# A change to a kernel

A Trainium2 kernel in raw Bass. Each change is traced through the code before it is run; then its result is given, and at the end why.

## The inputs

From the reference program:

~~~python
kernel_name = 'mk_xattn_ffn_d2_seqx_r2_54a787'
~~~

The reference program's inputs, by name, type and shape:

~~~text
x: float32 [2, 2048, 512]
ctx_1024: float32 [2, 128, 512]
itok_BxS_0_511: int32 [2, 2048]
L0_xattn_Wq: float32 [512, 512]
L0_xattn_Wkv: float32 [1024, 512]
L0_xattn_Wo: float32 [512, 512]
L0_ffn_rhs: float32 [512, 512]
L1_xattn_in_proj_weight: float32 [1536, 512]
L1_xattn_in_proj_bias: float32 [1536]
L1_xattn_out_w: float32 [512, 512]
L1_xattn_out_b: float32 [512]
L1_ffn_w_switch: float32 [512, 8]
L1_ffn_b_switch: float32 [8]
L1_ffn_w1: float32 [8, 512, 2048]
L1_ffn_b1: float32 [8, 2048]
L1_ffn_w2: float32 [8, 2048, 512]
L1_ffn_b2: float32 [8, 512]
~~~

## The kernel

This version passes the check below. Parts that the changes do not touch are left out, as marked.

~~~python
import numpy as np
import concourse.bass as bass
from concourse import mybir
from contextlib import ExitStack
P = 128
B, S, D = 2, 2048, 512
T = B * S
KEYS = 128
H, HD = 16, 32
KC = D // P
HPC = H // KC
SUP = 512
NSUB = SUP // P
NSUP = T // SUP
NSUP_B = NSUP // B
NT = T // P
E, F = 8, 2048
CAP = T // 2 // E
RT = CAP // P
# ... lines 20 to 22 left out
ROW = D + 4
# ... lines 24 to 30 left out
NS = 2 * NSUP
RING = 6
def build(nc, x, ctxT, segT, seg, wq0, wkv0, wo0, rhs, wqkv1, bq1, bk1, bv1, wo1, bo1,
          wsw, bsw, w1, b1, w2, b2, out):
    fp32, bf16, f32r = mybir.dt.float32, mybir.dt.bfloat16, mybir.dt.float32r
    i32, u32 = mybir.dt.int32, mybir.dt.uint32
    ALU, ACT, AX = mybir.AluOpType, mybir.ActivationFunctionType, mybir.AxisListType
    x2_dram = nc.dram_tensor("x2_scratch", [T, D], fp32, kind="Internal").ap()
    slots_dram = nc.dram_tensor("slots_scratch", [E * CAP, ROW], fp32, kind="Internal").ap()
# ... lines 40 to 43 left out
    slot_tiles = slots_dram.rearrange("(n p) d -> n p d", p=P)
    ctx = ExitStack()
    with ctx:
# ... lines 47 to 50 left out
        def sb(name, shape, dt):
            return attn.enter_context(nc.sbuf_tensor(name, shape, dt))
        def sem(name):
            return ctx.enter_context(nc.semaphore(name))
# ... lines 55 to 70 left out
        inv = sb("inv", [P, SUP], fp32)
# ... lines 72 to 102 left out
        t_moments, t_mean_var = sb("t_moments", [P, NSUB, 6], fp32), sb("t_mean_var", [P, NSUB, 2], fp32)
        t_var_eps, t_rstd = sb("t_var_eps", [P, NSUB], fp32), sb("t_rstd", [P, NSUB], fp32)
# ... lines 105 to 115 left out
        pick = sb("pick", [P, E], fp32)
        logits, expl = sb("logits", [P, NSUB, E], fp32), sb("expl", [P, NSUB, E], fp32)
        top8, top_at = sb("top8", [P, NSUB, 8], fp32), sb("top_at", [P, NSUB, 8], u32)
        route, psum_e, pmax, scale_t = (sb("route", [P, NSUB], fp32), sb("psum_e", [P, NSUB], fp32),
                                        sb("pmax", [P, NSUB], fp32), sb("scale_t", [P, NSUB], fp32))
        lane8 = sb("lane8", [P, E], fp32)
        onehot = sb("onehot", [P, NSUB, E], bf16)
# ... lines 123 to 129 stand in the diff
        bv_sb = rscale
        bo_sb = zrow[:, 0:D]
        wk_stage = (probs[:, :, :], xn[:, :, :])
# ... lines 133 to 138 left out
        LAST = NS - 1
        def raw_of(s, m):
            if s == LAST and m >= KC // 2:
                return c_raw_last[:, m - KC // 2, :]
            return c_raw[:, (KC * s + m) % RING, :]
        def c_of(s):
            return (c_full, cT_hi, cT_lo) if s < LAST else (c_full_last, qT_lo, qT_hi)
        def xn_of(s):
            return probs if s == LAST - 1 else xn
        def xs_of(s):
            return xs0 if s < NSUP or (s - NSUP) % 2 else xs1
# ... lines 150 to 152 left out
        def mb(name, shape, dt):
            return moe.enter_context(nc.sbuf_tensor(name, shape, dt))
        NR = NU
        w1_raw = mb("w1_raw", [P, NR, KC, UF], fp32)
        w2_raw = mb("w2_raw", [P, NR, UC, D], fp32)
        w2_hi, w2_lo = mb("w2_hi", [P, 2, UC, D], f32r), mb("w2_lo", [P, 2, UC, D], f32r)
        tT_hi, tT_lo = mb("tT_hi", [P, KC, CAP], f32r), mb("tT_lo", [P, KC, CAP], f32r)
        hid = mb("hid", [P, 2, UC, CAP], fp32)
# ... lines 161 to 173 stand in the diff
        hT_bank, y_bank, tt_bank = (banks[0:2], banks[6:8]), banks[2:4], banks[4:6]
        def out_bank(s, j):
            return st_bank[0] if (s, j) in ((LAST - 1, 2), (LAST, 1), (LAST, 3)) else o_bank
        def rt_bank(s, j):
            if s >= LAST - 1:
                return st_bank[1 + j % 2]
            return (o_bank, pv_bank if s < LAST - 2 else q_bank)[j % 2]
        def log_bank(s):
            return o_bank if s < LAST - 2 else pv_bank if s == LAST - 1 else q_bank
        def counts(s):
# ... lines 184 to 189 stand in the diff
            return (st_bank[j], (pv_bank, q_bank, st_bank[2], st_bank[3])[j])[m == KC - 1]
        ld_w = {n: sem("ld_" + n) for n in
                ("ctx", "wk0", "wv0", "wk1", "wv1", "wq0", "wo0", "wq1", "wo1", "rhs", "small", "bv", "bo")}
        consts_ready, pool_step, dve_step = sem("consts_ready"), sem("pool_step"), sem("dve_step")
        bias_scaled, dve_consts, met = sem("bias_scaled"), sem("dve_consts"), sem("met")
# ... lines 195 to 210 left out
        st_done, exp_done = sem("st_done"), sem("exp_done")
        pv_done, craw_done, sum_done = sem("pv_done"), sem("craw_done"), sem("sum_done")
        inv_done, inv_store, invb_load = sem("inv_done"), sem("inv_store"), sem("invb_load")
        c_mul, c_hi_done, c_lo_done = sem("c_mul"), sem("c_hi_done"), sem("c_lo_done")
        o_done, res_done, xb_biased = sem("o_done"), sem("res_done"), sem("xb_biased")
# ... lines 216 to 220 left out
        rt_done, rt_evac, r_log, r_log_evac, r_lt, r_lt_evac = (
            sem("rt_done"), sem("rt_evac"), sem("r_log"), sem("r_log_evac"), sem("r_lt"), sem("r_lt_evac"))
# ... lines 223 to 235 stand in the diff
        SMALL = [(seg_col[:, :], segT), (bq_sb[:, :], bq1), (bk_sb[:, :], bk1),
                 (wsw_sb[:, :, 0:E], wsw.rearrange("(k p) n -> p k n", p=P)), (bsw_sb[0:E, :], bsw), (b1_sb[:, :], b1)]
# ... lines 238 to 240 left out
        SLOTS_ALL = 16 * NT
        def layer(s):
            return s // NSUP
# ... lines 244 to 253 left out
        def wait(e, s, v):
            if not isinstance(v, int) or v > 0:
                e.wait_ge(s, v)
        def wait_apart(e, s, v):
            wait(e, s, v)
            e.sem_inc(met, 1)
# ... lines 260 to 267 left out
        def _(sp):
            def load(dst, src, s):
                sp.dma_start(dst, src).then_inc(s, 16)
            def chunked(w):
                return w.rearrange("(k p) n -> p k n", p=P)
            def load_x(s, j, dst, sems):
                if layer(s) == 1:
                    sp.wait_ge(x2_store[j], 16 * (s - NSUP + 1))
                load(dst[:, j, :], (x_tiles, x2_tiles)[layer(s)][NSUB * (s % NSUP) + j, :, :], sems[j])
# ... lines 277 to 285 left out
            sp.wait_ge(consts_ready, 4)
            for dst, src in SMALL:
                load(dst, src, ld_w["small"])
            for j in range(NSUB):
                sp.wait_ge(xT_done, j + 1)
                load_x(1, j, xa, xa_load)
            load(wk_stage[1], chunked(wqkv1[:, D:2 * D]), ld_w["wk1"])
            load(wv_stage[1], chunked(wqkv1[:, 2 * D:3 * D]), ld_w["wv1"])
            load(bv_sb[:, :], bv1.to_broadcast([P, D]), ld_w["bv"])
            w1_u = w1.rearrange("e (k p) (u f) -> e u p k f", p=P, u=NU)
            w2_u = w2.rearrange("e (u c p) d -> e u p c d", p=P, u=NU)
# ... lines 297 to 303 stand in the diff
                    load(tok[:, r, :], slot_tiles[RT * e + r, :, :], tok_load)
                load(b2_sb[:, :], b2[bass.ds(e, 1), :].to_broadcast([P, D]), b2_load)
            def w1_load(e, u):
                load(w1_raw[:, u, :, :], w1_u[e, u, :, :, :], w_load[0][u])
            def w2_load(e, u):
                load(w2_raw[:, u, :, :], w2_u[e, u, :, :, :], w_load[1][u])
            def unit_loads(e, u):
                wait(sp, w_lo_done[0], NU * (e - 1) + u + 1)
                w1_load(e, u)
                wait(sp, w_lo_done[1], NU * (e - 1) + u + 1)
# ... lines 314 to 320 left out
                result_loads(e)
            def inverse_rows(s):
# ... lines 323 to 332 stand in the diff
            def bias_rows(s, j):
                sp.wait_ge(res_done, NSUB * (s - 1) + j + 1)
                load_x(s, j, xb, xb_load)
            def plain_rows(s, j):
                n = NSUB * (s - NSUP) + j
                sp.wait_ge(r_plain, n + 1)
                load(out_tiles[n, :, :], xn_of(s)[:, j, :], plain_store if s < LAST - 1 else plain_late)
            for i in range(-2, NS - 1):
                F, X, O, TT = i + 1, i + 2, i - 1, i - 2
# ... lines 342 to 344 left out
                if X > 1 and real(X):
                    for j in range(NSUB):
                        sp.wait_ge(xT_done, NSUB * (X - 1) + j + 1)
                        load_x(X, j, xa, xa_load)
                if 0 < X < NSUP:
                    sp.wait_ge(seg_clamped, X)
                    load_seg(X)
                if i == -1:
                    sp.wait_ge(wq_done, 1)
                    load(w_stage, chunked(wo0), ld_w["wo0"])
                if i == 0:
                    sp.wait_ge(wo_done, 1)
                    load(w_stage, chunked(rhs), ld_w["rhs"])
                if i == 3:
                    sp.wait_ge(rhs_done, KC)
                    load(w_stage, chunked(wqkv1[:, 0:D]), ld_w["wq1"])
                if i == 7:
                    sp.wait_ge(wq_done, 2)
                    load(w_stage, chunked(wo1), ld_w["wo1"])
                    sp.wait_ge(slot_zero, 16 * E * RT)
# ... lines 365 to 367 left out
                if i == 1:
                    sp.wait_ge(v_done, 2 * B)
                    for j in range(NSUB):
                        load_x(0, j, xb, xb_load)
                if real(TT):
                    bias_rows(O, NSUB - 1)
                    for j in range(NSUB):
                        n = NSUB * TT + j
                        if layer(TT) == 0:
                            sp.wait_ge(x2_done, n + 1)
# ... lines 378 to 383 left out
                if 2 <= i < 6:
                    sp.wait_ge(zrow_done, 1)
                    for n in range(NSUB * (i - 2), NSUB * (i - 1)):
                        load(slot_tiles[n, :, :], zrow[:, :], slot_zero)
            inverse_rows(LAST - 1)
# ... lines 389 to 395 stand in the diff
                plain_rows(LAST - 2, j)
            sp.wait_ge(q_done, KC * NS)
            for u in range(NU):
                if u == NU // 2:
                    sp.wait_ge(c_mul, KC * NS)
# ... lines 401 to 403 left out
            sp.wait_ge(st_done, HPC * KC * NS)
            sp.wait_ge(pv_done, KC * NS)
            for u in range(NU):
# ... lines 407 to 413 stand in the diff
            expert(0, True, units=False)
            with sp.Fori(1, E - 1) as e:
                expert(e, True)
            expert(E - 1, False)
        @block.gpsimd
        def _(pool):
            g_ = nc.gpsimd
            steps = [0]
            def step(ins):
                steps[0] += 1
                ins.then_inc(pool_step, 1)
                pool.wait_ge(pool_step, steps[0])
            def sets(s):
# ... lines 427 to 431 left out
                g_.tensor_scalar(seg_f[:, :], seg_f[:, :], set_add[:, 0:1], set_inv[:, 0:1],
                                 ALU.add, ALU.mult).then_inc(seg_step, 1)
                pool.wait_ge(seg_step, 3 * s + 1)
                g_.tensor_scalar(seg_n[:, :], seg_f[:, :], MAGIC, -MAGIC, ALU.add, ALU.add).then_inc(seg_step, 1)
                pool.wait_ge(seg_step, 3 * s + 2)
                g_.tensor_tensor(seg_f[:, :], seg_f[:, :], seg_n[:, :], ALU.subtract).then_inc(seg_step, 1)
                pool.wait_ge(seg_step, 3 * s + 3)
                wait(pool, st_done, HPC * KC * (s - 1))
                g_.tensor_scalar(q_sets[:, s % 2, :], seg_f[:, :], set_top[:, 0:1], 1.0,
                                 ALU.is_lt, ALU.mult).then_inc(sets_done, 1)
            def inverse_root(ve, mv, r, ready, count, mid, mid_count, done):
                wait_apart(pool, ready, count)
                g_.tensor_scalar(ve, mv, EPS, 0.0, ALU.add, ALU.add).then_inc(mid, 1)
                pool.wait_ge(mid, mid_count)
                n = ve.shape[1]
                g_.tensor_tensor(r, ve, eps_half[:, 0:n], ALU.pow).then_inc(done, 1)
# ... lines 448 to 451 left out
            g_.affine_select(out=ident[:, :], in_=ident[:, :], compare_op=ALU.not_equal, fill=1.0,
                             base=0, pattern=[[-1, P]], channel_multiplier=1).then_inc(consts_ready, 1)
# ... lines 454 to 456 left out
            g_.iota(set_num[:, :], pattern=[[0, 1]], base=0, channel_multiplier=1,
                    allow_small_or_imprecise_dtypes=True).then_inc(consts_ready, 1)
            g_.memset(wsw_sb[:, :, :], 0.0).then_inc(consts_ready, 1)
            g_.memset(bsw_sb[:, :], 0.0).then_inc(consts_ready, 1)
# ... lines 461 to 466 left out
            for g in range(HPC):
                step(g_.affine_select(out=picks, in_=picks,
                                      compare_op=ALU.not_equal, fill=1.0, base=-HD * g,
                                      pattern=[[-1, KC], [0, KEYS]], channel_multiplier=1))
                for r in (KC, KC + 1):
                    step(g_.affine_select(out=picks[:, :, KEYS - 1:KEYS], in_=picks[:, :, KEYS - 1:KEYS],
                                          compare_op=ALU.not_equal, fill=1.0, base=-(HD * g + r),
                                          pattern=[[0, KC], [0, 1]], channel_multiplier=1))
            step(g_.tensor_copy(kaux[:, :, :], picks))
            g_.memset(negm[:, :, :, :], 0.0).then_inc(consts_ready, 1)
# ... lines 477 to 484 left out
            g_.affine_select(out=upto[:, :], in_=upto[:, :], compare_op=ALU.is_ge, fill=0.0,
                             base=0, pattern=[[1, P]], channel_multiplier=-1).then_inc(consts_ready, 1)
            step(g_.memset(zrow[:, :], 0.0))
            g_.iota(zrow[:, D:D + 1].bitcast(i32), pattern=[[0, 1]], base=NOWHERE,
                    channel_multiplier=0).then_inc(zrow_done, 1)
            g_.memset(carry[:, :], 0.0)
            g_.memset(onesb[:, :], 1.0)
            g_.iota(lane8[:, :], pattern=[[1, E]], base=0, channel_multiplier=0,
                    allow_small_or_imprecise_dtypes=True)
# ... lines 494 to 499 stand in the diff
                                      base=-HD * k, pattern=[[-1, E]], channel_multiplier=1))
            pool.sem_inc(consts_ready, 1)
            def ln_columns(s):
                wait(pool, m_done, s)
                pool.wait_ge(dve_consts, 2)
                for c, part in enumerate((ln_hi[:, :].bitcast(fp32), ln_lo[:, :])):
                    g_.tensor_copy(negm[:, :, :, KC + c],
                                   part[:, NSUB * s:NSUB * (s + 1)].unsqueeze(2).to_broadcast([P, NSUB, HPC]))\
                        .then_inc(ln_col, 1)
            def add_residual(s, j):
                pool.wait_ge(f_deq, NSUB * s + j + 1)
                g_.tensor_tensor(xs0[:, j, 0:D], xs0[:, j, 0:D], xn[:, j, :], ALU.add).then_inc(x2_done, 1)
            def bias_xb(s, j):
                pool.wait_ge(xb_load[j], 16 * (s + 1))
                if s == NSUP and j == 0:
                    pool.wait_ge(ld_w["bo"], 16)
                g_.tensor_tensor(xb[:, j, :], xb[:, j, :], bo_sb, ALU.add).then_inc(xb_biased, 1)
            def scatter_rows(s):
                wait_apart(pool, r_slot, s - NSUP + 1)
                if s == NSUP:
# ... lines 520 to 527 stand in the diff
                int8_tail = real(TT) and layer(TT) == 0
                if i == -2:
                    continue
                if real(TT):
                    tail_root(TT, 1)
                if real(O) and layer(O) == 1:
                    for j in range(NSUB):
                        bias_xb(O, j)
# ... lines 536 to 542 left out
                if F == NSUP:
                    pool.wait_ge(m_done, NSUP)
                    g_.memset(negm[:, :, :, KC:KC + 2], 0.0).then_inc(ln_col, 1)
# ... lines 546 to 551 left out
            tail_root(LAST - 2, 1)
            for j in range(NSUB):
                bias_xb(LAST - 1, j)
# ... lines 555 to 582 stand in the diff
        @block.scalar
        def _(act):
            a = nc.scalar
            def k_high(L, m):
                act.wait_ge(k_done, KC * L + m + 1)
                src = (st_bank[2], st_bank[3], pv_bank, o_bank)[m] if L == 0 else o_bank
# ... lines 589 to 593 left out
            def exps(s, m):
                for g in range(HPC):
                    act.wait_ge(st_done, HPC * (KC * s + m) + g + 1)
                    if g == 0:
                        wait(act, sum_done, KC * s + m)
                    a.activation(probs[:, g, :], st_bank[g][:, :], ACT.Exp).then_inc(exp_done, 1)
            def q_high(s, m):
                act.wait_ge(q_done, KC * s + m + 1)
                wait(act, st_done, HPC * (KC * (s - 1) + m + 1))
# ... lines 603 to 607 left out
            def c_copy(s, m):
                n = KC * s + m
                act.wait_ge(pv_done, n + 1)
                if s == LAST and m >= KC // 2:
                    act.wait_ge(q_done, KC * NS)
                else:
                    wait(act, c_mul, n + 1 - RING)
                if n < RING:
                    act.wait_ge(v_done, B)
                a.activation(raw_of(s, m), pv_bank[:, :], ACT.Copy).then_inc(craw_done, 1)
            def c_high(s, m):
                act.wait_ge(c_mul, KC * s + m + 1)
                if s < LAST:
                    wait(act, o_done, NSUB * s)
                else:
                    act.wait_ge(st_done, HPC * KC * NS)
                full, hi, lo = c_of(s)
                a.activation(hi[:, m, :], full[:, m, :], ACT.Copy).then_inc(c_hi_done, 1)
# ... lines 626 to 636 left out
            def aux_copy(s):
                act.wait_ge(m_done, s + 1)
                wait(act, st_done, HPC * KC * s)
                a.activation(aux[:, :], st_bank[3][:, :], ACT.Copy).then_inc(aux_done, 1)
            def tail_norm(s, j):
# ... lines 642 to 644 left out
                elif s == LAST - 1:
                    act.wait_ge(sum_done, KC * NS)
# ... lines 647 to 698 left out
            for i in range(-2, NS - 1):
                F, X, O, TT = i + 1, i + 2, i - 1, i - 2
# ... lines 701 to 832 left out
            def hidden(e, u):
                c = NU * e + u
                wait(act, e_hlo, c - 1)
                for f in range(UC):
                    if f % 2 == 0:
                        act.wait_ge(e_h, RT * c + f // 2 + 1)
                    a.activation(hid[:, u % 2, f, :], hT_bank[u % 2][f // 2][:, CAP * (f % 2):CAP * (f % 2 + 1)], ACT.Relu,
                                 bias=b1_sb[:, bass.ds(c * UC + f, 1)]).then_inc(e_relu, 1)
# ... lines 841 to 849 left out
            act.wait_ge(sum_done, KC * NS)
            act.wait_ge(o_done, NSUB * NS)
# ... lines 852 to 858 stand in the diff
            hidden(0, 0)
            w2_high(0, 1)
            def expert(e, more):
                for u in range(NU):
                    one, two = ahead(e, u, 1, more), ahead(e, u, 2, more)
                    if more and u == NU - 2:
                        rows_high(e + 1)
                    if two:
# ... lines 867 to 876 left out
        def _(dve):
            v = nc.vector
            steps = [0]
            def step(ins):
                steps[0] += 1
                ins.then_inc(dve_step, 1)
                dve.wait_ge(dve_step, steps[0])
            def aggregate(n_rows, mom, mv, s1, s2, n):
                for j in range(n_rows):
                    wait_apart(dve, s1, n_rows * n + j + 1)
                    v.bn_aggr(mv[:, j, :], mom[:, j, :]).then_inc(s2, 1)
            def x_stat(s):
                for j in range(NSUB):
                    dve.wait_ge(xa_load[j], 16 * (s + 1))
                    v.bn_stats(moments[:, j, :], xa[:, j, :]).then_inc(x_stats, 1)
                aggregate(NSUB, moments, mean_var, x_stats, x_aggr, s)
            def x_shifts(s):
                dve.wait_ge(x_rstd, s + 1)
                v.scalar_tensor_tensor(shift[:, :], mean_var[:, :, 0], -1.0, rstd[:, :],
                                       ALU.mult, ALU.mult).then_inc(x_shift, 1)
            def k_low(L, m):
# ... lines 898 to 901 left out
                if L == 0:
                    v.tensor_tensor(kT_lo[:, L, :, m, :], src, hi, ALU.subtract).then_inc(k_lo_done, 1)
                else:
                    v.scalar_tensor_tensor(kT_lo[:, L, :, m, :], src, bk_sb[:, m:m + 1], hi,
                                           ALU.add, ALU.subtract).then_inc(k_lo_done, 1)
            def v_copy(L, b):
# ... lines 908 to 910 left out
                else:
                    dve.wait_ge(ld_w["bv"], 16)
                    v.tensor_tensor(v_sb[:, L, b, :], o_bank[:, :], bv_sb[:, :], ALU.add).then_inc(v_evac, 1)
            def wq_low(L):
                dve.wait_ge(wq_hi_done, L + 1)
                v.scalar_tensor_tensor(wq_lo[:, :, :], w_stage, SCALE, wq_hi[:, :, :].bitcast(fp32),
                                       ALU.mult, ALU.subtract).then_inc(wq_done, 1)
            def wo_low(L):
                dve.wait_ge(wo_hi_done, L + 1)
                v.tensor_tensor(wo_lo[:, :, :], w_stage, wo_hi[:, :, :].bitcast(fp32),
                                ALU.subtract).then_inc(wo_done, 1)
# ... lines 922 to 941 left out
            def rhs_scale():
# ... lines 943 to 945 left out
                dve.sem_inc(rhs_evac, 1)
            def rhs_inverse():
                step(v.reciprocal(xn[:, 1, :], rscale[:, :]))
            def rhs_quantise(k):
# ... lines 950 to 952 left out
                v.tensor_scalar(rq[:, k, :], xn[:, 0, :], MAGIC, MAGIC, ALU.add, ALU.subtract).then_inc(rhs_done, 1)
            def row_max(s, m):
                for g in range(HPC):
                    dve.wait_ge(r_done, HPC * (KC * s + m) + g + 1)
                    if m == 0 and g == 0:
                        dve.wait_ge(consts_ready, 5)
# ... lines 959 to 975 left out
            def key_sets():
# ... lines 977 to 987 left out
                v.tensor_scalar(k_sets[:, :], key_row[:, :], set_top[:, 1:2], HIDE,
                                ALU.is_gt, ALU.mult).then_inc(sets_ready, 1)
            def x_low(s, j):
                dve.wait_ge(xT_hi_done, NSUB * s + j + 1)
                v.tensor_tensor(xT_lo[:, :, cols128(j)],
                                x_bank(s, j)[:, :].rearrange("p (k t) -> p k t", k=KC),
                                xT_hi[:, :, cols128(j)].bitcast(fp32), ALU.subtract).then_inc(xT_lo_done, 1)
            def q_low(s, m):
                dve.wait_ge(q_hi_done, KC * s + m + 1)
                if layer(s) == 0:
                    v.tensor_tensor(qT_lo[:, m, :], q_bank[:, :], qT_hi[:, m, :].bitcast(fp32),
                                    ALU.subtract).then_inc(q_lo_done, 1)
                else:
                    v.scalar_tensor_tensor(qT_lo[:, m, :], q_bank[:, :], bq_sb[:, m:m + 1],
                                           qT_hi[:, m, :].bitcast(fp32), ALU.add, ALU.subtract)\
                        .then_inc(q_lo_done, 1)
            def inverse(s, h):
                half = slice(SUP // 2 * h, SUP // 2 * (h + 1))
                if h == 0:
                    dve.wait_ge(sum_done, KC * (s + 1))
                    wait(dve, inv_store, 16 * s)
# ... lines 1009 to 1018 stand in the diff
                dve.wait_ge(c_hi_done, KC * s + m + 1)
                full, hi, lo = c_of(s)
                v.tensor_tensor(lo[:, m, :], full[:, m, :], hi[:, m, :].bitcast(fp32),
                                ALU.subtract).then_inc(c_lo_done, 1)
            def residual(s, j):
                dve.wait_ge(o_done, NSUB * s + j + 1)
                if layer(s) == 0:
                    dve.wait_ge(xb_load[j], 16 * (s + 1))
                    wait(dve, x2_store[j], 16 * s)
                    if s == 0:
# ... lines 1029 to 1035 stand in the diff
                        dve.wait_ge(r_plain, NSUB * (LAST - 1 - NSUP))
                v.tensor_tensor(xs_of(s)[:, j, 0:D], out_bank(s, j)[:, :], xb[:, j, :], ALU.add).then_inc(res_done, 1)
            def tail_stat(s, h):
                for j in (2 * h, 2 * h + 1):
                    dve.wait_ge(res_done, NSUB * s + j + 1)
                    v.bn_stats(t_moments[:, j, :], xs_of(s)[:, j, 0:D]).then_inc(t_stats, 1)
                for j in (2 * h, 2 * h + 1):
                    wait_apart(dve, t_stats, NSUB * s + j + 1)
                    v.bn_aggr(t_mean_var[:, j, :], t_moments[:, j, :]).then_inc(t_aggr, 1)
# ... lines 1045 to 1050 stand in the diff
                two = slice(2 * h, 2 * h + 2)
                for j in (2 * h, 2 * h + 1):
                    dve.wait_ge(tn_done, NSUB * s + j + 1)
# ... lines 1054 to 1056 left out
                v.tensor_scalar(lscale[:, two], amax[:, two], 1e-12, float(np.float32(1) / np.float32(127)),
                                ALU.max, ALU.mult).then_inc(f_scale, 1)
                dve.wait_ge(f_scale, 2 * s + h + 1)
                v.reciprocal(linv[:, two], lscale[:, two]).then_inc(f_linv, 1)
            def dequantise(s, j):
                dve.wait_ge(f_acc, NSUB * s + j + 1)
                v.scalar_tensor_tensor(xn[:, j, :], f_bank[j][:, :], lscale[:, j:j + 1], rscale[:, :],
                                       ALU.mult, ALU.mult).then_inc(f_deq, 1)
# ... lines 1065 to 1072 left out
            def choose(s):
# ... lines 1074 to 1081 left out
                v.tensor_tensor(expl[:, :, :], logits[:, :, :],
                                top8[:, :, 0:1].to_broadcast([P, NSUB, E]), ALU.subtract).then_inc(r_negtop, 1)
# ... lines 1084 to 1087 left out
                v.tensor_tensor(onehot[:, :, :], lane8[:, :].unsqueeze(1).to_broadcast([P, NSUB, E]),
                                route[:, :].unsqueeze(2).to_broadcast([P, NSUB, E]), ALU.is_equal)\
                    .then_inc(r_hot, 1)
            def place_counts(s):
                n = s - NSUP
                dve.wait_ge(r_cum, n + 1)
                link(v.tensor_tensor(place[:, :, :], counts(s)[:, 0:NSUB * E].rearrange("p (j e) -> p j e", e=E),
# ... lines 1095 to 1107 stand in the diff
                link(v.scalar_tensor_tensor(slot_f[:, :], route[:, :], float(CAP), pos[:, :], ALU.mult, ALU.add))
# ... lines 1109 to 1116 stand in the diff
                                       ALU.mult, ALU.add).then_inc(r_plain, 1)
            dve.wait_ge(consts_ready, 2)
            set_shapes()
# ... lines 1120 to 1129 left out
            v.tensor_scalar(bq_sb[:, :], bq_sb[:, :], SCALE, 0.0, ALU.mult, ALU.add).then_inc(bias_scaled, 1)
            last_key()
            for i in range(-2, NS - 1):
                F, X, O, TT = i + 1, i + 2, i - 1, i - 2
                mid, fr, xx, oo, tt = real(i), real(F), X > 0 and real(X), real(O), real(TT)
                int8_tail, route_tail = tt and layer(TT) == 0, tt and layer(TT) == 1
                if i > -2:
# ... lines 1137 to 1196 left out
                    if fr:
                        q_low(F, 2)
                        row_max(F, 1)
# ... lines 1200 to 1205 stand in the diff
                    if oo:
                        residual(O, 0)
                    if route_tail:
# ... lines 1209 to 1246 left out
            for m in range(KC):
                c_scale(LAST - 1, m)
            for m in range(KC):
                c_low(LAST - 1, m)
            residual(LAST - 1, 0)
            choose(LAST - 2)
            residual(LAST - 1, 1)
# ... lines 1254 to 1270 stand in the diff
            residual(LAST, 1)
            tail_stat(LAST, 0)
            choose(LAST - 1)
            residual(LAST, 2)
            tail_shift(LAST, 0)
# ... lines 1276 to 1288 stand in the diff
                dve.wait_ge(w_hi_done[0], NU * e + u + 1)
                v.tensor_tensor(w1_lo[:, u % 2, :, :], w1_raw[:, u, :, :], w1_hi[:, u % 2, :, :].bitcast(fp32),
                                ALU.subtract).then_inc(w_lo_done[0], 1)
            def w2_low(e, u):
                dve.wait_ge(w_hi_done[1], NU * e + u + 1)
                v.tensor_tensor(w2_lo[:, u % 2, :, :], w2_raw[:, u, :, :], w2_hi[:, u % 2, :, :].bitcast(fp32),
                                ALU.subtract).then_inc(w_lo_done[1], 1)
            def rows_low(e):
                for r in range(RT):
                    dve.wait_ge(e_T_hi, RT * e + r + 1)
                    v.tensor_tensor(tT_lo[:, :, cols128(r)], tt_bank[r][:, :].rearrange("p (k t) -> p k t", k=KC),
                                    tT_hi[:, :, cols128(r)].bitcast(fp32), ALU.subtract).then_inc(e_T_lo, 1)
# ... lines 1301 to 1312 stand in the diff
                wait(dve, e_y, c - 1)
                v.tensor_tensor(h_lo[:, u % 2, :, :], hid[:, u % 2, :, :], h_hi[:, u % 2, :, :].bitcast(fp32),
                                ALU.subtract).then_inc(e_hlo, 1)
            def results(e):
# ... lines 1317 to 1320 left out
                for r in range(RT):
                    v.tensor_tensor(y_sb[:, r, :], y_bank[r][:, :], b2_sb[:, :], ALU.add).then_inc(e_yb, 1)
                v.tensor_copy(tok_id[:, :], tok[:, :, D].bitcast(i32)).then_inc(e_id, 1)
                for r in range(RT):
                    dve.wait_ge(e_yb, RT * e + r + 1)
                    v.scalar_tensor_tensor(y_sb[:, r, :], y_sb[:, r, :], tok[:, r, D + 1:D + 2], tok[:, r, 0:D],
                                           ALU.mult, ALU.add).then_inc(e_yout, 1)
# ... lines 1328 to 1334 stand in the diff
            w1_low(0, 1)
            hidden_low(0, 0)
            w2_low(0, 1)
            def expert(e, more):
                for u in range(NU):
                    one, two = ahead(e, u, 1, more), ahead(e, u, 2, more)
# ... lines 1341 to 1357 left out
        def _(pe):
# ... lines 1359 to 1391 left out
            def project_q(s, m):
                if m == 0:
                    pe.wait_ge(wq_done, layer(s) + 1)
# ... lines 1395 to 1472 left out
            def weighted(s, m):
                L, b, n = layer(s), batch(s), HPC * (KC * s + m + 1)
                pe.wait_ge(exp_done, n)
                wait(pe, craw_done, KC * s + m)
                if m == 0:
# ... lines 1478 to 1481 left out
                    wait(pe, inv_done, 2 * s)
# ... lines 1483 to 1495 left out
            def project_out(s, j):
                if j == 0:
                    pe.wait_ge(wo_done, layer(s) + 1)
# ... lines 1499 to 1516 left out
                mm.then_inc(o_done, 1)
            def int8_transpose(s, h):
                pe.wait_ge(f_z, NSUB * s + 2 * h + 2)
                if h == 0:
                    pe.wait_ge(craw_done, KC * (s + 2))
# ... lines 1522 to 1528 left out
            def int8_product(s, j):
# ... lines 1530 to 1532 left out
                if j < 2:
                    pe.wait_ge(exp_done, HPC * KC * (s + 2) + j + 1)
                elif j == 2:
                    pe.wait_ge(q_lo_done, KC * (s + 3) + 2)
                for k in range(KC):
                    mm = t.matmul(f_bank[j][:, :], zT[:, j % 2, k, :], rq[:, k, :], start=(k == 0), stop=(k == KC - 1))
                mm.then_inc(f_acc, 1)
# ... lines 1540 to 1545 stand in the diff
                    pe.wait_ge(res_done, NSUB * (s + 1))
                elif j == 1 and s < LAST - 2:
                    pe.wait_ge(craw_done, KC * (s + 2))
                elif j == 1:
                    pe.wait_ge(q_lo_done, KC * NS)
                elif j == 2:
                    pe.wait_ge(rt_evac, NSUB * n + 1)
                else:
                    pe.wait_ge(rt_evac, NSUB * n + 2)
                    if s < LAST - 2:
                        pe.wait_ge(craw_done, KC * (s + 2) + 1)
# ... lines 1557 to 1559 left out
                mm.then_inc(rt_done, 1)
            def route_logits(s):
                n = s - NSUP
# ... lines 1563 to 1569 stand in the diff
                        mm = t.matmul(log_bank(s)[head(k), cols128(j)], wsw_sb[:, k, :], xrT[j][:, k, :],
                                      start=True, stop=True, tile_position=(0, HD * k))
                mm.then_inc(r_log, 1)
# ... lines 1573 to 1579 left out
            def route_counts(s):
                pe.wait_ge(r_hot, s - NSUP + 1)
                for j in range(NSUB + 1):
                    for k in range(min(j, NSUB - 1) + 1):
                        full_tile = k < j
# ... lines 1585 to 1590 stand in the diff
                for c in range(KC):
                    mm = t.transpose(o_bank[:, cols128(c)], xn[:, 0, cols128(c)], ident[:, :])
# ... lines 1593 to 1600 left out
            pe.wait_ge(consts_ready, 1)
# ... lines 1602 to 1605 left out
            for i in range(-2, NS - 1):
                F, X, O, TT = i + 1, i + 2, i - 1, i - 2
# ... lines 1608 to 1710 left out
            logits_back(LAST - 2)
            project_out(LAST - 1, 1)
# ... lines 1713 to 1718 stand in the diff
            project_out(LAST, 0)
            route_transpose(LAST - 1, 2)
# ... lines 1721 to 1732 left out
            def rows_transpose(e):
                for r in range(RT):
                    pe.wait_ge(e_xn, RT * e + r + 1)
# ... lines 1736 to 1809 left out
~~~

## The check

Each version is built for the chip and then run in the instruction-level simulator with its race detector on. The run must end, and the outputs must be finite and agree with the reference within bounds. A version can fail by a data race, a semaphore race, a deadlock, NaN or inf, wrong values, a read of memory that it has not written, or a refusal by the build. The simulator fills memory that was never written with NaN and refuses most reads of bytes that still belong to an earlier tile. The race detector takes semaphore waits and drains, with what follows from them, as order. Queue order serves between TensorE's matmuls and transposes, except in the row-tile case below; on another engine it does not order a compute instruction's write after an earlier compute instruction's read, whatever the distance. It also counts as data races, when nothing orders them, two engines on one PSUM bank and 32-partition quadrant, reads included; two matmuls from different row tiles of one tiling mode into one bank and quadrant; and two Pool instructions in which different Q7 cores both read or both write the same 16 partitions, the cores being counted from each operand's start partition. A wait on an engine's compute instruction covers its earlier compute instructions. Most reads of SBUF or PSUM bytes last written under another tensor's name are refused, padding included.

## Change 1, to the kernel above

~~~diff
--- before.py
+++ after.py
@@ -123,7 +123,8 @@
         upto, onesb = sb("upto", [P, P], bf16), sb("onesb", [P, P], bf16)
         carry, place = sb("carry", [P, E], fp32), sb("place", [P, NSUB, E], fp32)
         pos, full = sb("pos", [P, NSUB], fp32), sb("full", [P, NSUB], fp32)
-        slot_f, slot = sb("slot_f", [P, NSUB], fp32), sb("slot", [P, NSUB], u32)
+        slot_f, slot = sb("slot_f", [P, NSUB], fp32), sb("slot", [P, 2, NSUB], u32)
+        spread = sb("spread", [P, KC, P], fp32)
         token_num = sb("token_num", [P, NT], i32)
         logP = q_sets[:, :, :].rearrange("p a b -> p (a b)").bitcast(fp32)
         w_stage = xs1[:, :, :].rearrange("p a b -> p (a b)")[:, 0:KC * D].rearrange("p (k n) -> p k n", k=KC)
@@ -161,13 +162,9 @@
         h_hi, h_lo = mb("h_hi", [P, 2, UC, CAP], f32r), mb("h_lo", [P, 2, UC, CAP], f32r)
         w1_hi, w1_lo = mb("w1_hi", [P, 2, KC, UF], f32r), mb("w1_lo", [P, 2, KC, UF], f32r)
         tok = mb("tok", [P, RT, ROW], fp32)
-        tokn = mb("tokn", [P, RT, D], fp32)
+        tokn = mb("tokn", [P, RT, ROW], fp32)
         b2_sb = mb("b2_sb", [P, D], fp32)
         y_sb = mb("y_sb", [P, RT, D], fp32)
-        e_moments = mb("e_moments", [P, RT, 6], fp32)
-        e_mean_var = mb("e_mean_var", [P, RT, 2], fp32)
-        e_var_eps = mb("e_var_eps", [P, RT], fp32)
-        e_rstd = mb("e_rstd", [P, RT], fp32)
         tok_id = mb("tok_id", [P, RT], u32)
         banks = [ctx.enter_context(nc.psum_tensor(f"bank{i}", [P, 512], fp32)) for i in range(8)]
         st_bank, pv_bank, sum_bank, o_bank, q_bank = banks[0:4], banks[4], banks[5], banks[6], banks[7]
@@ -184,6 +181,7 @@
             return log_bank(s)[:, 2 * NSUB * E:(3 * NSUB + 1) * E]
         def x_bank(s, j):
             return (st_bank[0], st_bank[1], q_bank, sum_bank)[j] if s == 0 else st_bank[X_BANK[j]]
+        spread_bank = (st_bank[3], st_bank[1], st_bank[2], pv_bank)
         z_bank = (pv_bank, o_bank)
         f_bank = (st_bank[0], st_bank[1], q_bank, o_bank)
         def r_bank(m, j):
@@ -223,13 +221,13 @@
         r_step, r_negtop, r_exp, r_hot, r_cum, r_place, r_slot, r_plain = (
             sem("r_step"), sem("r_negtop"), sem("r_exp"), sem("r_hot"), sem("r_cum"), sem("r_place"),
             sem("r_slot"), sem("r_plain"))
-        plain_store, plain_late, slot_store = sem("plain_store"), sem("plain_late"), sem("slot_store")
+        plain_store, plain_late = sem("plain_store"), sem("plain_late")
+        slot_store = [sem("slot_store0"), sem("slot_store1")]
         w_load = [[sem(f"w{n}_load{r}") for r in range(NR)] for n in (1, 2)]
         w_hi_done = [sem(f"w{n}_hi_done") for n in (1, 2)]
         w_lo_done = [sem(f"w{n}_lo_done") for n in (1, 2)]
         tokn_load, tok_load, b2_load = sem("tokn_load"), sem("tok_load"), sem("b2_load")
-        e_stats, e_aggr, e_rstd_step, e_rstd_done, e_xn = (sem("e_stats"), sem("e_aggr"), sem("e_rstd_step"),
-                                                      sem("e_rstd"), sem("e_xn"))
+        e_xn, scattered, spread_done = sem("e_xn"), sem("scattered"), sem("spread_done")
         e_T, e_T_hi, e_T_lo = sem("e_T"), sem("e_T_hi"), sem("e_T_lo")
         e_h, e_relu, e_hhi, e_hlo = sem("e_h"), sem("e_relu"), sem("e_hhi"), sem("e_hlo")
         e_y, e_yb, e_yout, e_id, y_store = sem("e_y"), sem("e_yb"), sem("e_yout"), sem("e_id"), sem("y_store")
@@ -297,7 +295,7 @@
             def rows_load(e):
                 wait(sp, e_T, RT * e)
                 for r in range(RT):
-                    load(tokn[:, r, :], slot_tiles[RT * e + r, :, 0:D], tokn_load)
+                    load(tokn[:, r, :], slot_tiles[RT * e + r, :, :], tokn_load)
             def result_loads(e):
                 wait(sp, e_yout, RT * e)
                 for r in range(RT):
@@ -323,10 +321,7 @@
                 sp.wait_ge(inv_done, 2 * (s + 1))
                 load(inv_dram[s % 2, :, :].rearrange("g (m n) -> (g m) n", m=KC), inv[0:P:8, :], inv_store)
                 sp.wait_ge(inv_store, 16 * (s + 1))
-                if s < LAST:
-                    wait(sp, o_done, NSUB * s)
-                else:
-                    sp.wait_ge(st_done, HPC * KC * NS)
+                wait(sp, o_done, NSUB * s)
                 for g in range(HPC):
                     load(c_of(s)[0][head(g), :, :].rearrange("p m n -> p (m n)"),
                          inv_dram[s % 2, g:g + 1, :].to_broadcast([HD, KC * SUP]), invb_load)
@@ -389,7 +384,6 @@
             bias_rows(LAST - 1, NSUB - 1)
             bias_rows(LAST, 0)
             bias_rows(LAST, 1)
-            inverse_rows(LAST)
             bias_rows(LAST, 2)
             bias_rows(LAST, 3)
             for j in range(NSUB):
@@ -407,7 +401,8 @@
                 w2_load(0, u)
             for j in range(NSUB):
                 plain_rows(LAST, j)
-            sp.wait_ge(slot_store, SLOTS_ALL)
+            sp.wait_ge(slot_store[0], SLOTS_ALL // 2)
+            sp.wait_ge(slot_store[1], SLOTS_ALL // 2)
             sp.wait_ge(plain_store, PLAIN_ALL)
             sp.wait_ge(plain_late, LATE_ALL)
             rows_load(0)
@@ -494,6 +489,11 @@
             g_.iota(token_num[:, :], pattern=[[P, NT]], base=0, channel_multiplier=1)
             g_.memset(xs0[:, :, D:ROW], 0.0)
             g_.memset(xs1[:, NSUB - 1, ROW - NSUB * (ROW - D):ROW], 0.0)
+            step(g_.memset(spread[:, :, :], 0.0))
+            step(g_.affine_select(out=spread[:, :, :].rearrange("q m (g n) -> q m g n", g=HPC),
+                                  in_=spread[:, :, :].rearrange("q m (g n) -> q m g n", g=HPC),
+                                  compare_op=ALU.not_equal, fill=1.0, base=0,
+                                  pattern=[[-(HD // KC), KC], [-HD, HPC], [0, HD]], channel_multiplier=1))
             step(g_.memset(pick[:, :], 0.0))
             for k in range(KC):
                 step(g_.affine_select(out=pick[:, :], in_=pick[:, :], compare_op=ALU.not_equal, fill=1.0,
@@ -520,8 +520,8 @@
                     pool.wait_ge(slot_zero, 16 * E * RT)
                 for j in range(NSUB):
                     pool.indirect_dma_start(
-                        slots_dram, bass.IndirectOffsetOnAxis(ap=slot[:, j:j + 1], axis=0),
-                        xs_of(s)[:, j, :], None, bounds_check=E * CAP - 1, oob_is_err=False).then_inc(slot_store, 16)
+                        slots_dram, bass.IndirectOffsetOnAxis(ap=slot[:, s % 2, j:j + 1], axis=0),
+                        xs_of(s)[:, j, :], None, bounds_check=E * CAP - 1, oob_is_err=False).then_inc(slot_store[s % 2], 16)
             for i in range(-2, NS - 1):
                 F, X, O, TT = i + 1, i + 2, i - 1, i - 2
                 mid = real(i)
@@ -555,28 +555,24 @@
             tail_root(LAST - 1, 0)
             bias_xb(LAST, 0)
             bias_xb(LAST, 1)
+            bias_xb(LAST, 2)
             tail_root(LAST - 1, 1)
+            bias_xb(LAST, 3)
             scatter_rows(LAST - 2)
-            bias_xb(LAST, 2)
-            bias_xb(LAST, 3)
             tail_root(LAST, 0)
             tail_root(LAST, 1)
             scatter_rows(LAST - 1)
             scatter_rows(LAST)
-            def roots(e):
-                inverse_root(e_var_eps[:, :], e_mean_var[:, :, 1], e_rstd[:, :], e_aggr, RT * (e + 1),
-                             e_rstd_step, e + 1, e_rstd_done)
+            pool.sem_inc(scattered, 1)
             def scatter(e):
                 for r in range(RT):
                     wait_apart(pool, e_yout, RT * e + r + 1)
                     pool.indirect_dma_start(
                         out, bass.IndirectOffsetOnAxis(ap=tok_id[:, r:r + 1], axis=0),
                         y_sb[:, r, :], None, bounds_check=T - 1, oob_is_err=False).then_inc(y_store, 16)
-            roots(0)
             pool.wait_ge(plain_store, PLAIN_ALL)
             pool.wait_ge(plain_late, LATE_ALL)
             with pool.Fori(0, E - 1) as e:
-                roots(e + 1)
                 scatter(e)
             scatter(E - 1)
             pool.wait_ge(y_store, 16 * E * RT)
@@ -852,7 +848,8 @@
             w2_high(0, 0)
             act.wait_ge(plain_store, PLAIN_ALL)
             act.wait_ge(plain_late, LATE_ALL)
-            act.wait_ge(slot_store, 16 * NT)
+            act.wait_ge(slot_store[0], SLOTS_ALL // 2)
+            act.wait_ge(slot_store[1], SLOTS_ALL // 2)
             w1_high(0, 0)
             rows_high(0)
             w1_high(0, 1)
@@ -1009,10 +1006,15 @@
                 v.reciprocal(inv[:, half], sum_bank[:, half]).then_inc(inv_done, 1)
             def c_scale(s, m):
                 n = KC * s + m
+                full = c_of(s)[0]
+                if m == 0:
+                    dve.wait_ge(craw_done, KC * (s + 1))
+                if s == LAST:
+                    dve.wait_ge(spread_done, m + 1)
+                    v.tensor_tensor(full[:, m, :], spread_bank[m][:, :], raw_of(s, m), ALU.mult).then_inc(c_mul, 1)
+                    return
                 if m == 0:
                     dve.wait_ge(invb_load, 16 * HPC * (s + 1))
-                    dve.wait_ge(craw_done, KC * (s + 1))
-                full = c_of(s)[0]
                 v.tensor_tensor(full[:, m, :], raw_of(s, m), full[:, m, :],
                                 ALU.mult).then_inc(c_mul, 1)
             def c_low(s, m):
@@ -1029,7 +1031,7 @@
                         dve.wait_ge(v_done, 2 * B)
                 else:
                     dve.wait_ge(xb_biased, NSUB * (s - NSUP) + j + 1)
-                    wait(dve, slot_store, 16 * NSUB * (s - NSUP - 1))
+                    wait(dve, slot_store[s % 2], 16 * NSUB * ((s - NSUP) // 2))
                     if s in (NSUP, NSUP + 1):
                         dve.wait_ge(x2_store[j], 16 * NSUP)
                     if s == LAST:
@@ -1045,6 +1047,10 @@
             def tail_shift(s, h):
                 two = slice(2 * h, 2 * h + 2)
                 dve.wait_ge(t_rstd_done, 2 * s + h + 1)
+                if layer(s) == 1:
+                    v.tensor_copy(xs_of(s)[:, two, D + 2], t_rstd[:, two])
+                    v.scalar_tensor_tensor(xs_of(s)[:, two, D + 3], t_mean_var[:, two, 0], -1.0, t_rstd[:, two],
+                                           ALU.mult, ALU.mult)
                 v.scalar_tensor_tensor(t_shift[:, two], t_mean_var[:, two, 0], -1.0, t_rstd[:, two],
                                        ALU.mult, ALU.mult).then_inc(t_shift_done, 1)
             def token_scale(s, h):
@@ -1095,13 +1101,14 @@
                                      carry[:, :].unsqueeze(1).to_broadcast([P, NSUB, E]), ALU.add))
                 link(v.tensor_tensor(carry[:, :], counts(s)[:, NSUB * E:(NSUB + 1) * E], carry[:, :], ALU.add))
                 dve.sem_inc(r_place, 1)
-            def place_tokens(s):
-                n = s - NSUP
-                dve.wait_ge(r_exp, n + 1)
+            def place_scale(s):
+                dve.wait_ge(r_exp, s - NSUP + 1)
                 link(v.tensor_reduce(psum_e[:, :], expl[:, :, :], AX.X, ALU.add))
                 link(v.reciprocal(pmax[:, :], psum_e[:, :]))
                 link(v.reciprocal(psum_e[:, :], pmax[:, :]))
                 link(v.tensor_tensor(scale_t[:, :], pmax[:, :], psum_e[:, :], ALU.mult))
+            def place_tokens(s):
+                n = s - NSUP
                 link(v.tensor_tensor(place[:, :, :], place[:, :, :], onehot[:, :, :], ALU.mult))
                 link(v.tensor_reduce(pos[:, :], place[:, :, :], AX.X, ALU.add))
                 mark(v.tensor_scalar(full[:, :], pos[:, :], CAP + 0.5, float(NOWHERE), ALU.is_gt, ALU.mult))
@@ -1109,8 +1116,8 @@
                 link(v.tensor_tensor(slot_f[:, :], slot_f[:, :], full[:, :], ALU.add))
                 mark(v.tensor_copy(xs_of(s)[:, :, D + 1], scale_t[:, :]))
                 mark(v.tensor_copy(xs_of(s)[:, :, D].bitcast(i32), token_num[:, NSUB * n:NSUB * (n + 1)]))
-                wait(dve, slot_store, 16 * NSUB * n)
-                v.tensor_scalar(slot[:, :], slot_f[:, :], -1.0, 0.0, ALU.add, ALU.add).then_inc(r_slot, 1)
+                wait(dve, slot_store[s % 2], 16 * NSUB * (n // 2))
+                v.tensor_scalar(slot[:, s % 2, :], slot_f[:, :], -1.0, 0.0, ALU.add, ALU.add).then_inc(r_slot, 1)
                 assert count[0] == ROUTE_STEPS * (n + 1)
             def plain(s, j):
                 v.scalar_tensor_tensor(xn_of(s)[:, j, :], xn_of(s)[:, j, :], scale_t[:, j:j + 1], xs_of(s)[:, j, 0:D],
@@ -1200,6 +1207,7 @@
                     if xx and not route_tail:
                         x_shifts(X)
                     if route_tail:
+                        place_scale(TT)
                         place_tokens(TT)
                     if i == 1:
                         rhs_inverse()
@@ -1254,17 +1262,18 @@
             tail_stat(LAST - 1, 0)
             inverse(LAST, 0)
             inverse(LAST, 1)
+            tail_shift(LAST - 1, 0)
             residual(LAST - 1, 2)
-            tail_shift(LAST - 1, 0)
+            for m in range(KC):
+                c_scale(LAST, m)
             place_counts(LAST - 2)
-            place_tokens(LAST - 2)
+            for m in range(KC):
+                c_low(LAST, m)
             residual(LAST - 1, 3)
             tail_stat(LAST - 1, 1)
+            place_scale(LAST - 2)
+            place_tokens(LAST - 2)
             tail_shift(LAST - 1, 1)
-            for m in range(KC):
-                c_scale(LAST, m)
-            for m in range(KC):
-                c_low(LAST, m)
             for j in range(NSUB):
                 plain(LAST - 2, j)
             residual(LAST, 0)
@@ -1276,13 +1285,16 @@
             residual(LAST, 3)
             tail_stat(LAST, 1)
             tail_shift(LAST, 1)
+            place_scale(LAST - 1)
             place_counts(LAST - 1)
             place_tokens(LAST - 1)
             for j in range(NSUB):
                 plain(LAST - 1, j)
             choose(LAST)
+            place_scale(LAST)
             place_counts(LAST)
             place_tokens(LAST)
+            dve.wait_ge(scattered, 1)
             for j in range(NSUB):
                 plain(LAST, j)
             def w1_low(e, u):
@@ -1301,12 +1313,8 @@
             def rows_norm(e):
                 dve.wait_ge(tokn_load, 16 * RT * (e + 1))
                 for r in range(RT):
-                    v.bn_stats(e_moments[:, r, :], tokn[:, r, :]).then_inc(e_stats, 1)
-                aggregate(RT, e_moments, e_mean_var, e_stats, e_aggr, e)
-                dve.wait_ge(e_rstd_done, e + 1)
-                for r in range(RT):
-                    v.tensor_scalar(tokn[:, r, :], tokn[:, r, :], e_mean_var[:, r, 0:1], e_rstd[:, r:r + 1],
-                                    ALU.subtract, ALU.mult).then_inc(e_xn, 1)
+                    v.tensor_scalar(tokn[:, r, 0:D], tokn[:, r, 0:D], tokn[:, r, D + 2:D + 3], tokn[:, r, D + 3:D + 4],
+                                    ALU.mult, ALU.add).then_inc(e_xn, 1)
             def hidden_low(e, u):
                 c = NU * e + u
                 dve.wait_ge(e_hhi, c + 1)
@@ -1328,7 +1336,8 @@
             w2_low(0, 0)
             dve.wait_ge(plain_store, PLAIN_ALL)
             dve.wait_ge(plain_late, LATE_ALL)
-            dve.wait_ge(slot_store, SLOTS_ALL)
+            dve.wait_ge(slot_store[0], SLOTS_ALL // 2)
+            dve.wait_ge(slot_store[1], SLOTS_ALL // 2)
             rows_norm(0)
             w1_low(0, 0)
             rows_low(0)
@@ -1540,6 +1549,8 @@
             def route_transpose(s, j):
                 n = s - NSUP
                 pe.wait_ge(tn_done, NSUB * s + j + 1)
+                if s == LAST - 1 and j == 0:
+                    pe.wait_ge(c_mul, KC * LAST + 3)
                 if s >= LAST - 1:
                     pe.wait_ge(rt_evac, NSUB * n + j - 1)
                 elif j == 0:
@@ -1563,7 +1574,7 @@
                 pe.wait_ge(consts_ready, 7)
                 pe.wait_ge(rt_evac, NSUB * (n + 1))
                 if s >= LAST - 1:
-                    pe.wait_ge(craw_done, KC * NS)
+                    pe.wait_ge(c_mul, KC * NS)
                     pe.wait_ge(r_place, n - 1)
                 for j in range(NSUB):
                     for k in range(KC):
@@ -1585,6 +1596,14 @@
                         mm = t.matmul(counts(s)[:, E * j:E * (j + 1)], (onesb if full_tile else upto)[:, :],
                                       onehot[:, k, :], start=(k == 0), stop=(k == min(j, NSUB - 1)))
                 mm.then_inc(r_cum, 1)
+            def spread_inverse():
+                pe.wait_ge(consts_ready, 7)
+                pe.wait_ge(exp_done, HPC * KC * NS)
+                pe.wait_ge(craw_done, KC * NS)
+                pe.wait_ge(inv_done, 2 * NS)
+                for m in range(KC):
+                    t.matmul(spread_bank[m][:, :], spread[:, m, :], inv[:, :],
+                             start=True, stop=True).then_inc(spread_done, 1)
             def rhs_transpose():
                 pe.wait_ge(rhs_amax, 1)
                 pe.wait_ge(v_evac, 2 * B)
@@ -1713,6 +1732,7 @@
             weighted(LAST, 3)
             project_out(LAST - 1, 2)
             route_counts(LAST - 2)
+            spread_inverse()
             project_out(LAST - 1, 3)
             route_transpose(LAST - 1, 0)
             route_transpose(LAST - 1, 1)
~~~

### Trace

1. The hunks, in order.
- `slot` becomes [P, 2, NSUB], and `spread` [P, KC, P] fp32 joins the attention set.
- `tokn` widens to ROW, and the four expert statistics buffers go.
- `spread_bank` names st3, st1, st2, pv.
- `slot_store` is split by parity. `scattered` and `spread_done` are new.
- `rows_load` fetches whole rows. `inverse_rows(LAST)` goes.
- Pool builds `spread`, scatters by parity, reorders its tail, raises `scattered` and drops `roots`.
- ACT waits on both slot semaphores.
- DVE's `c_scale(LAST)` reads PSUM, `tail_shift` writes columns D+2 and D+3, and `place_scale` is split off.
- DVE's tail is reordered, and `rows_norm` uses the stored statistics.
- PE gets `spread_inverse` and three changed waits.

2. Mapping of `spread`. T = 4096, so NSUP = 8, NS = 16, LAST = 15, KC = 4, HPC = 4 and HD = 32. The old store sent `inv[0:P:8]` to `(g m)`, so head g, chunk m lies on partition 32g+8m. The affine value is q - 8m - 32g. Where it is zero, fill 1 is written, for every n in 0..31. For m=1, output partition 40 (g=1) selects q=40. The product `spread.T @ inv` gives inv[32g+8m], the value the DMA used to broadcast. Both operands are fp32 in SBUF, the output is 512 fp32, and each matmul has start and stop set: one bank each, legal.

3. Can 0 × inf arise, since the matmul contracts all 128 rows of `inv`? `inverse` takes the reciprocal of the whole `sum_bank[:, half]`, so every row is written. The sum matmuls (1483 to 1495) are left out. An unwritten row would already have met the DVE reciprocal in the version that passes. This is indirect evidence, so some doubt stays.

4. Building `spread`. The memset and the select both go through `step`, which waits on `pool_step`, so Pool's same-engine dependency is ordered. They come before `pool.sem_inc(consts_ready, 1)`. The increments are ident, set_num, wsw, bsw, negm and upto = 6, then this one = 7. PE's `wait_ge(consts_ready, 7)` covers them.

5. Banks on the PE side. `spread_inverse` waits `exp_done` 256 (ACT has left the st banks), `craw_done` 64 (pv is free) and `inv_done` 32. The DVE row_max reads come before those exps. DVE `residual(14,2)` reads st0, which is not in `spread_bank`. `project_out(14,3)` uses o_bank. `route_transpose(14,0)` writes st1 and (14,1) writes st2, after `c_mul` ≥ 4*15+3 = 63, so the reads of st3, st1 and st2 are finished. The read of pv is the 64th. `route_logits(14)` writes `log_bank(14)` = pv and now waits `c_mul` 64. No bank is left exposed.

6. `c_scale(15,m)` has one PSUM input and one SBUF input, which the Trainium skill's PSUM page allows (at most one tensor input from PSUM). Its destination `c_full_last` was formerly guarded by `st_done` on SP. Now `spread_done` comes from a PE instruction later than every st matmul, and PE had itself seen `inv_done` 32. The declaration of `c_full_last` is left out. The DVE reads since `inverse` are of xb, st0 and the t_ statistics, with no printed overlap.

7. Removing the last `inv_store`. `inverse(15,0)` waits 16*15 = 240, met by s=0..14. `invb_load` is waited only in the s<LAST branch, up to stage 14. No printed wait needs the sixteenth.

8. Does weight prefetch overwrite `inv` or `spread` too early? SP issues w1 loads after `plain_rows(13)`, which waits `r_plain`. Those DVE instructions now follow `c_scale(15)`, so the PE reads are done. The later buffers wait for still more.

9. Parity counts. s=8 and 9 wait 0. s=10 waits slot_store[0] ≥ 64 (scatter 8), s=11 waits 64 of [1], and s=15 waits 64*3 = 192 (scatters 9, 11, 13). `xs_of` alternates in step with `s % 2`. The totals are 4*64 = 256 = 512//2. `slot` has the same parity and its rewrite waits `n//2` groups. Each wait is for all increments then possible, so no partial DMA count can satisfy it.

10. Columns D+2 and D+3. `tail_shift(s,h)` writes them after `t_rstd_done`, and the following `t_shift` instruction reads the same sources. The scatter waits `r_slot`, raised by a later DVE instruction, which covers both unsignalled writes. The earlier scatter of the same xs buffer was awaited in `residual`. Could `t_mean_var` be overwritten while still read? `tail_stat` waits `t_stats` from bn_stats issued after those reads. Pool's next t_rstd write waits a later `t_aggr`. Both orders hold.

11. Expert rows. The formula is x*rstd + (-mean*rstd), with the statistics of the very columns 0:D that are scattered. An unused slot row is zrow, giving 0*0+0 = 0, as normalising zeros gave. `tokn` is loaded full width before D+2 is read. The pointer scalars are both fp32 and disjoint from the in-place output. The next load waits `e_T`, after `e_xn`.

12. `place_scale`. Its writes of `scale_t` follow reads by `plain(s-1)`, and queue order on DVE would not settle that. For s=14, `tail_stat(15,·)` waits on `t_stats` after `plain(13)`. For s=15, assuming `link` waits on its own step (its body is left out), the chain before the scale_t write covers `plain(14)`. The link total between asserts is unchanged: 13, 14 and 15 each complete before the next `choose`.

13. Deadlock over the tail. DVE runs inverse(15), tail_shift(14,0), residual(14,2), c_scale(15), place_counts(13), c_low(15), residual(14,3). PE has project_out(14,2), then route_counts(13) (needs choose(13), earlier), then spread (needs inverse, earlier). tail_shift(14,0) needs Pool's tail_root(14,0), whose bias_xb(14,·) inputs are earlier. Pool's bias_xb(15,2) needs residual(14,2), and bias_xb(15,3) needs residual(14,3), both ahead of scatter_rows(13). residual(15,0) needs scatter 13, whose place_tokens(13) comes earlier. No cycle there.

14. c_low(15) needs ACT's `c_high(15)`. If ACT issues tail_norm(14,2) before c_high(15), it would wait for tail_shift(14,1), which DVE now reaches only after c_low(15). That would be a cycle. ACT's tail order lies in 701 to 832, left out and unchanged. PE has project_out(15,0) before route_transpose(14,2), which hints that c_high precedes the second half, and tail_shift(14,0) still precedes c_scale. The question stays open.

15. `scattered` is raised after scatter_rows(15) is issued, which needs r_slot 8 from place_tokens(15), ahead of the DVE wait. Pool's next waits, on plain stores, come after the increment, so there is no cycle.

16. Space. Attention grows by 2048+16 bytes, the expert set changes little, and the total cannot be formed.

17. Weighing. No printed line shows a fault. The unseen ACT order (a hang) ranks first among the doubts, then space. The riskiest new access is PE's route_transpose(14,0) into st1 against DVE's read of `spread_bank[1]`, closed by `pe.wait_ge(c_mul, KC * LAST + 3)`. The forecast is a pass.

Verdict before the run: it passes the check (chance of passing: 76 in 100).

### Result

The version passed the check. It also gave the right result on a Trainium2 chip.

## Why change 1 passed

A near version failed with a semaphore race:

~~~text
SemaphoreRace: Pool (I-1329) increments semaphore 216:slot_store from 64 to 80 and is not ordered after DVE (I-5901)'s wait for it >= 64, which can be met by Pool (I-1292) (incremented it to 16), Pool (I-1295) (incremented it to 32), Pool (I-1298) (incremented it to 48), Pool (I-1301) (incremented it to 64) and also by Pool (I-1295) (incremented it to 32), Pool (I-1298) (incremented it to 48), Pool (I-1301) (incremented it to 64) and this update: on hardware the wait may pass after either.
~~~

From that version to this one (the hunks that bear on the fault; 3 others are left out):

~~~diff
--- before.py
+++ after.py
@@ -222,5 +222,6 @@
             sem("r_step"), sem("r_negtop"), sem("r_exp"), sem("r_hot"), sem("r_cum"), sem("r_place"),
             sem("r_slot"), sem("r_plain"))
-        plain_store, plain_late, slot_store = sem("plain_store"), sem("plain_late"), sem("slot_store")
+        plain_store, plain_late = sem("plain_store"), sem("plain_late")
+        slot_store = [sem("slot_store0"), sem("slot_store1")]
         w_load = [[sem(f"w{n}_load{r}") for r in range(NR)] for n in (1, 2)]
         w_hi_done = [sem(f"w{n}_hi_done") for n in (1, 2)]
@@ -520,5 +522,5 @@
                     pool.indirect_dma_start(
                         slots_dram, bass.IndirectOffsetOnAxis(ap=slot[:, s % 2, j:j + 1], axis=0),
-                        xs_of(s)[:, j, :], None, bounds_check=E * CAP - 1, oob_is_err=False).then_inc(slot_store, 16)
+                        xs_of(s)[:, j, :], None, bounds_check=E * CAP - 1, oob_is_err=False).then_inc(slot_store[s % 2], 16)
             for i in range(-2, NS - 1):
                 F, X, O, TT = i + 1, i + 2, i - 1, i - 2
@@ -1029,5 +1032,5 @@
                 else:
                     dve.wait_ge(xb_biased, NSUB * (s - NSUP) + j + 1)
-                    wait(dve, slot_store, 16 * NSUB * (s - NSUP - 1))
+                    wait(dve, slot_store[s % 2], 16 * NSUB * ((s - NSUP) // 2))
                     if s in (NSUP, NSUP + 1):
                         dve.wait_ge(x2_store[j], 16 * NSUP)
@@ -1114,5 +1117,5 @@
                 mark(v.tensor_copy(xs_of(s)[:, :, D + 1], scale_t[:, :]))
                 mark(v.tensor_copy(xs_of(s)[:, :, D].bitcast(i32), token_num[:, NSUB * n:NSUB * (n + 1)]))
-                wait(dve, slot_store, 16 * NSUB * (n - 1))
+                wait(dve, slot_store[s % 2], 16 * NSUB * (n // 2))
                 v.tensor_scalar(slot[:, s % 2, :], slot_f[:, :], -1.0, 0.0, ALU.add, ALU.add).then_inc(r_slot, 1)
                 assert count[0] == ROUTE_STEPS * (n + 1)
~~~

The tight place is the DVE wait before a scatter's buffers are reused. In `residual(10, 0)` it needs the four DMAs of `scatter_rows(8)`, 4 × 16 = 64. Just before it, in the same loop trip, `place_tokens(9)` raises `r_slot` to 2 and lets `scatter_rows(9)` start.

In the near version `wait(dve, slot_store, 16 * NSUB * (n - 1))` is 0 for n = 1, so nothing holds that release until 64 has been seen. The fifth DMA's increment (64 to 80) can then stand in for one of the first four. The message shows this: its second set leaves out I-1292 and includes the update. It does not name the source wait; `residual(10, 0)` is the likely one.

The starting kernel waited `16 * NSUB * n` = 64 there, ahead of `r_slot` 2.

This version uses `slot_store[s % 2]`. Scatter 9 raises only index 1. The next increments of index 0 come from scatter 10, whose `r_slot` 3 follows `place_tokens(10)` on DVE, after the wait for 64. The deciding rule comes from the message, and the Trainium skill's DMA page agrees: with two DMAs in flight on one semaphore, a wait may pass on the later one's early completions.

The trace in hindsight. The forecast was right. Step 9 decided it: with s=10 waiting 64 on index 0 and s=15 waiting 192 on index 1, each wait takes all increments then possible. It gave the totals but not the link that makes them so, `r_slot` of the same-parity successor coming after the wait. One count in step 1 is false: PE gets two changed waits, not three (the added `c_mul` wait in `route_transpose` and the `craw_done` wait in `route_logits` that became `c_mul`); nothing in the forecast rested on it. Steps 3, 12 and 14 rested on left-out lines (the sum matmuls, the body of `link`, the ACT tail order), and step 16 could not form a total. The passing run and the right result on the chip settle these for this program: no NaN, race or hang appeared, and the space sufficed.

To carry over. When a buffer fed to scatters is doubled and its wait relaxed by one group, check whether any of the next group's increments on the same semaphore is ordered neither after a wait on the older group nor after the increments which that wait counts; if so, one semaphore per slot keeps the counts unambiguous.
